# A change to a kernel

A Trainium2 kernel in raw Bass for eight cores. Each change is traced through the code before it is run; then its result is given, and at the end why.

## The inputs

From the reference program:

~~~python
kernel_name = 'mk_hybrid_d1_jaxref_1024_42e826'
~~~

The reference program's inputs, by name, type and shape, before any split over the cores:

~~~text
L0_attn_a_x: float32 [8, 2048, 1024]
L0_attn_a_gamma: float32 [1024]
L0_attn_a_beta: float32 [1024]
L0_attn_a_W_in: float32 [4096, 1024]
L0_attn_a_b_in: float32 [4096]
L0_attn_a_conv_w: float32 [2048, 15]
L0_attn_a_conv_b: float32 [2048]
L0_attn_a_W_x: float32 [96, 2048]
L0_attn_a_W_dt: float32 [2048, 64]
L0_attn_a_b_dt: float32 [2048]
L0_attn_a_A_log: float32 [2048, 16]
L0_attn_a_D_param: float32 [2048]
L0_attn_a_W_out: float32 [1024, 2048]
L0_attn_a_b_out: float32 [1024]
L0_attn_b_Wq: float32 [1024, 1024]
L0_attn_b_bq: float32 [1024]
L0_attn_b_Wk: float32 [1024, 1024]
L0_attn_b_bk: float32 [1024]
L0_attn_b_Wv: float32 [1024, 1024]
L0_attn_b_bv: float32 [1024]
L0_ffn_W1: float32 [4096, 1024]
L0_ffn_b1: float32 [4096]
L0_ffn_W2: float32 [1024, 4096]
L0_ffn_b2: float32 [1024]
L0_ffn_scale: float32 []
~~~

## The kernel

This version passes the check below. Parts that the changes do not touch are left out, as marked.

~~~python
import numpy as np
import contextlib
import ml_dtypes
import concourse.bass as bass
import concourse.mybir as mybir
from concourse.bass_utils import run_bass_kernel_spmd
F32 = mybir.dt.float32
BF16 = mybir.dt.bfloat16
AF = mybir.ActivationFunctionType
ALU = mybir.AluOpType
AX = mybir.AxisListType
L = 2048
D = 1024
# ... lines 14 to 16 left out
CH = ((0, 256), (256, 384), (640, 384), (1024, 384), (1408, 384), (1792, 256))
NCH = len(CH)
TOK = [t for _, t in CH]
NT = [t // 128 for _, t in CH]
TL = [t0 // 128 for t0, _ in CH]
# ... lines 22 to 27 stand in the diff
W_WO, W_W1, W_W2, W_QK, W_V = 0, (16, 104), (48, 136), 80, 96
# ... lines 29 to 330 stand in the diff
        return nc.dram_tensor(name, list(shape), dt, kind=kind).ap()
    hx = dram("x", [L, D])
# ... lines 333 to 339 left out
    h_Wz = dram("Wzp", [16, 128, 1024])
# ... lines 341 to 348 left out
    s_Wz = dram("s_Wz", [16, 128, 1024], BF16, kind="Internal")
    s_Wx = dram("s_Wx", [128, 16 * 96], BF16, kind="Internal")
    s_Wo = dram("s_Wo", [16, 128, 1024], BF16, kind="Internal")
# ... lines 352 to 360 left out
    def psum(name, shape, dt):
        return es.enter_context(nc.psum_tensor(name, list(shape), dt))
    def sem(name):
        return es.enter_context(nc.semaphore(name))
# ... lines 365 to 371 stand in the diff
    dg_mk = sem("dg_mk"); dg_st = sems("dg_st", 2); dg_ld = sems("dg_ld", 2); cv_mm = sem("cv_mm"); cv_ev = sem("cv_ev")
    db_mm = sem("db_mm"); wx_ld = sem("wx_ld"); db_ev = sem("db_ev"); row_st = sem("row_st"); bb_ld = sem("bb_ld"); bc_ld = sem("bc_ld")
    wz_ld = sems("wz_ld", 2); dt_mm = sem("dt_mm"); sp_act = sem("sp_act"); dl_add = sem("dl_add"); dx_mul = sem("dx_mul")
    bx_mul = sem("bx_mul"); da_exp = sem("da_exp"); ca_ld = sem("ca_ld"); sc_dve = sem("sc_dve"); ca_st = sem("ca_st")
    g_mul = sem("g_mul"); y_mm = sem("y_mm"); z_mm = sem("z_mm"); z_ev = sem("z_ev"); yd_add = sem("yd_add")
    yf_mul = sem("yf_mul")
    pw_ld = sems("pw_ld", NPW); pw_mm = sem("pw_mm"); xq_ld = sems("xq_ld", 3); xl_act = sem("xl_act")
    wo_mm = sem("wo_mm"); wo_ad = sem("wo_ad"); ln_ag = sem("ln_ag"); ln_xn = sem("ln_xn"); ln_rs = sem("ln_rs"); ln_tr = sem("ln_tr")
    ln_ev = sem("ln_ev"); lt_es = sem("lt_es"); lt_ld = sem("lt_ld"); lt_cp = sem("lt_cp")
    u_mm = sem("u_mm"); u_ev = sem("u_ev"); h_mm = sem("h_mm"); h_ev = sem("h_ev"); v_mm = sem("v_mm"); v_ev = sem("v_ev")
    o_mm = sem("o_mm"); o_ad = sem("o_ad"); out_st = sem("out_st")
    qk_ev = sem("qk_ev"); vv_mm = sem("vv_mm"); vv_ev = sem("vv_ev"); s_mm = sem("s_mm"); s_sub = sem("s_sub")
# ... lines 384 to 389 left out
    brow = sb("brow", [128, D], BF16)
# ... lines 391 to 414 left out
    xn_m = sb("xn_m", [128, 2, 8, TM], BF16)
# ... lines 416 to 418 left out
    dA = sb("dA", [128, 3, 4 * PT], F32)
    hall = sb("hall", [128, 3, 8 * PT], BF16)
    delta = sb("delta", [128, 2, TM], F32)
    lnt = sb("lnt", [128, TM], F32)
    dxb = sb("dxb", [128, TM], BF16)
# ... lines 424 to 433 left out
    pw = sb("pw", [128, NPW, 1024], BF16)
# ... lines 435 to 459 left out
    def bf(bank):
        return bank[:, :].bitcast(BF16)
    def segs(buf, n, t):
        return buf[:, 0:n * (t + 2)].rearrange("p (n t) -> p n t", n=n)
# ... lines 464 to 476 stand in the diff
            if name == "init":
                e.dma_start(out=eye[:, :], in_=h_eye).then_inc(c_ld, 16)
                e.dma_start(out=vec[:, :], in_=h_vec).then_inc(c_ld, 16)
                e.dma_start(out=sel[:, :, :], in_=h_sel).then_inc(c_ld, 16)
                e.dma_start(out=scl[:, :], in_=h_scale.broadcast_to((128, 1))).then_inc(c_ld, 16)
# ... lines 482 to 511 left out
            elif name == "diag_load":
# ... lines 513 to 516 left out
                e.wait_ge(cv_mm, k - 1)
# ... lines 518 to 526 stand in the diff
                p, = a
                e.wait_ge(db_ev, p + 1)
                e.dma_start(out=s_rows[p, :, 0:TOK[p]], in_=dtl[64:96, p % 2, 0:TOK[p]]).then_inc(row_st, 16)
            elif name in ("b_load", "c_load"):
# ... lines 531 to 538 left out
            elif name == "pw_load":
# ... lines 540 to 543 left out
                elif 16 <= i < 48 or 104 <= i < 136:
                    src, kind = s_W1[i - (16 if i < 48 else 104), :, :], "1"
                elif i < 80 or i >= 136:
                    src, kind = s_W2[i - (48 if i < 80 else 136), :, :], "2"
                elif i < 96:
                    src, kind = s_Wqk[i - 80, :, :], "q"
                else:
                    src, kind = s_Wv[i - 96, :, :], "v"
# ... lines 552 to 555 left out
                e.dma_start(out=pw[:, w % NPW, :], in_=src).then_inc(pw_ld[w % NPW], 16)
            elif name == "xq_load":
                q, j = a
                if q >= 1:
# ... lines 560 to 570 stand in the diff
                e.dma_start(out=E1s[0:4, f, :], in_=esr[1:9:2, 0, :]).then_inc(lt_ld, 16)
# ... lines 572 to 581 left out
    def pool_program(e):
        for name, *a in STEPS:
            if name == "init":
# ... lines 585 to 590 stand in the diff
                    e.dma_start(out=s_Wx, in_=h_Wx).then_inc(cs_x, 16)
                elif kind == "d":
                    e.dma_start(out=WdtT[:, :], in_=h_Wdt).then_inc(cs_d, 16)
                elif kind == "i":
# ... lines 595 to 601 stand in the diff
                    e.dma_start(out=s_W1[4 * i:4 * i + 4, :, :], in_=h_W1[4 * i:4 * i + 4, :, :]).then_inc(cs_1, 16)
                elif kind == "2":
                    e.dma_start(out=s_W2[4 * i:4 * i + 4, :, :], in_=h_W2[4 * i:4 * i + 4, :, :]).then_inc(cs_2, 16)
                elif kind == "q":
                    e.dma_start(out=s_Wqk[4 * i:4 * i + 4, :, :], in_=h_Wqk[4 * i:4 * i + 4, :, :]).then_inc(cs_q, 16)
# ... lines 607 to 614 stand in the diff
                    e.wait_ge(tl_sv, k - 15)
                e.tensor_copy(out=xinp[:, k % 2, 0:14], in_=tail[:, c, :]).then_inc(tl_hd, 1)
            elif name == "carry_ld":
# ... lines 618 to 626 left out
            elif name == "carry_st":
# ... lines 628 to 631 left out
                e.tensor_copy(out=carry[:, c, 8 * b:8 * b + 8].rearrange("p (n o) -> p n o", o=1), in_=segs(hall[:, h % 3, :], 8, t)[:, :, t + 1:t + 2]).then_inc(ca_st, 1)
    def tensor_program(e):
        convs = zs = 0
        for name, *a in STEPS:
# ... lines 636 to 643 stand in the diff
                elif p >= 1:
                    e.wait_ge(db_ev, p)
                for k in range(8):
# ... lines 647 to 654 stand in the diff
                else:
                    e.wait_ge(xi_ev, k)
                for kk in range(8):
                    mm = e.matmul(out=psF0[:, 0:t], lhsT=wxi[:, k % 2, kk * 128:(kk + 1) * 128], rhs=xn_m[:, p % 2, kk, 0:t],
# ... lines 659 to 666 stand in the diff
                    e.wait_ge(dg_mk, k + 1)
# ... lines 668 to 701 left out
            elif name == "z":
                g, = a
                p, t = g // 16, TOK[g // 16]
                e.wait_ge(wz_ld[g % 2], 16 * (g // 2 + 1))
                e.wait_ge(cv_ev, convs)
                if g >= 1:
                    e.wait_ge(z_ev, g)
                for kk in range(8):
# ... lines 710 to 713 left out
            elif name == "y":
# ... lines 715 to 719 left out
                for n in range(8):
                    mm = e.matmul(out=psY[:, 0:t], lhsT=eye[:, :], rhs=segs(hall[:, h % 3, :], 8, t)[:, n, 2:2 + t],
                                  start=(b == 0 and n == 0), stop=(b == 1 and n == 7))
                mm.then_inc(y_mm, 1)
            elif name == "wo":
# ... lines 725 to 732 stand in the diff
                for kk in range(2):
                    for j in range(n):
                        at = n * o + j
                        if kp == 0 and kk == 0 and at >= 4:
                            e.wait_ge(wo_ad, half_ix(q, 0, at - 4) + 1)
                        mm = e.matmul(out=psP[at % 4][:, :], lhsT=xcy[:, q % 2, 2 * kp + kk, j * 128:(j + 1) * 128],
                                      rhs=pw[:, w % NPW, kk * 512:(kk + 1) * 512], start=(kp == 0 and kk == 0), stop=False)
                mm.then_inc(pw_mm, 1)
                if kp == 7:
                    for j in range(n):
# ... lines 743 to 750 stand in the diff
                mm.then_inc(ln_tr, 1)
# ... lines 752 to 862 left out
            elif name == "av":
# ... lines 864 to 868 left out
                for ib in range(2):
                    for hl in range(8):
                        at = (hl // 2) * 128 + (hl % 2) * 64
# ... lines 872 to 876 left out
    def scalar_program(e):
        for name, *a in STEPS:
            if name == "init":
                e.wait_ge(c_ld, N_CONST)
                e.activation(out=vec[:, V_A:V_A + 256], in_=vec[:, V_A:V_A + 256], func=AF.Exp)
                e.drain()
# ... lines 883 to 890 stand in the diff
                e.activation(out=rs0[:, :], in_=rs0[:, :], func=AF.Exp, scale=-0.5)
                e.drain()
                e.activation(out=nr0[:, :], in_=nm0[:, i:i + 1], func=AF.Copy, scale=rs0[:, 0:1])
                e.activation(out=s1[:, i:i + 1], in_=rs0[:, 1:2], func=AF.Copy, bias=1.0)
                e.activation(out=s2[:, i:i + 1], in_=nm0[:, i:i + 1], func=AF.Copy, scale=rs0[:, 1:2])
# ... lines 896 to 903 stand in the diff
                for k in range(8):
                    o = e.activation(out=xn_m[:, p % 2, k, j * 128:(j + 1) * 128], in_=bf(psF0)[:, k * 128:(k + 1) * 128],
# ... lines 906 to 913 stand in the diff
                e.wait_ge(tl_hd, k + 1)
# ... lines 915 to 922 stand in the diff
                e.activation(out=xcy[:, p % 2, c, 0:t], in_=psF1[:, 0:t], func=AF.Silu, bias=col(V_CB, c)).then_inc(cv_ev, 1)
            elif name == "dbl_ev":
# ... lines 925 to 931 left out
            elif name == "sp":
# ... lines 933 to 936 left out
                    e.wait_ge(dl_add, g)
                e.activation(out=lnt[:, 0:t], in_=psF2[:, 0:t], func=AF.Abs, bias=col(V_BDT, c))
                if g >= 2:
                    e.wait_ge(dx_mul, g - 1)
                e.activation(out=delta[:, g % 2, 0:t], in_=psF2[:, 0:t], func=AF.Relu, bias=col(V_BDT, c))
                e.drain()
                e.activation(out=lnt[:, 0:t], in_=lnt[:, 0:t], func=AF.Exp, scale=-1.0)
# ... lines 944 to 963 stand in the diff
                e.wait_ge(z_mm, g + 1)
                if g >= 2:
                    e.wait_ge(yf_mul, g - 1)
                e.activation(out=sz[:, g % 2, 0:t], in_=psF1[:, 0:t], func=AF.Silu, bias=col(V_BIN, 16 + c)).then_inc(z_ev, 1)
# ... lines 968 to 1047 left out
    def vector_program(e):
# ... lines 1049 to 1051 left out
        for name, *a in STEPS:
# ... lines 1053 to 1071 left out
            elif name == "diag_mk":
# ... lines 1073 to 1076 left out
                e.tensor_mul(out=diag[:, k % 2, :, :],
# ... lines 1078 to 1085 stand in the diff
                e.drain()
# ... lines 1087 to 1175 left out
            elif name == "agg":
# ... lines 1177 to 1181 left out
                e.drain()
# ... lines 1183 to 1190 stand in the diff
                if q == 0 and j == 2 and s != 2:
                    e.wait_ge(lt_es, s // 2 + 1)
                e.tensor_scalar(out=xnB[:, i % 2, :], in0=xq[:, j, :], scalar1=nmu[:, j:j + 1], scalar2=rsd[:, j:j + 1],
                                op0=ALU.add, op1=ALU.mult).then_inc(ln_xn, 1)
            elif name == "smax":
                q, j = a
                i = 2 * TL[q] + j
                sc = psP[j % 2][:, :].rearrange("p (a k) -> p a k", a=8)
# ... lines 1199 to 1275 left out
~~~

## The check

Each version is built for the chip and then run in the instruction-level simulator with its race detector on. The run must end, and the outputs must be finite and agree with the reference within bounds. A version can fail by a data race, a semaphore race, a deadlock, NaN or inf, wrong values, a read of memory that it has not written, or a refusal by the build. The simulator fills memory that was never written with NaN and refuses most reads of bytes that still belong to an earlier tile.

## Change 1, to the kernel above

~~~diff
--- before.py
+++ after.py
@@ -22,6 +22,7 @@
 TM = max(TOK)
 PT = TM + 2
 UNITS = 16 * NCH
+CHUNK = [p for p in range(NCH) for _ in range(NT[p])]
 V_CB, V_DP, V_BIN, V_B1, V_BQ, V_BK, V_GAM, V_BET, V_CW, V_A, V_BDT, V_ONE = (
     0, 16, 32, 64, 96, 104, 112, 120, 128, 368, 624, 640)
 NVEC = 644
@@ -29,302 +30,274 @@
 W_ALL = 168
 NPW = 5
 CAST_I = (0, 1, 2, 4, 8, 12, 16)
-def pe_us(n):
-    return max(0.11, n * 0.25 / 512)
-FOLLOW = ("xi_load", "wx_load", "xi_ev", "diag_mk", "diag_st", "diag_load", "silu", "dbl_ev", "rows_st", "pw_load", "ln0_ev",
-          "u_ev", "gelu", "v_ev", "qk_ev", "vv_ev", "pt", "smax", "sexp", "ln_ev", "lora_cp", "at_add")
+N_CAST = {"o": 4, "1": 8, "2": 8, "q": 4, "v": 2}
+def ln_ix(q, s, j):
+    return 3 * TL[q] + (s - 1) * NT[q] + j
+LAT = 0.5
+SWITCH = 6.0
+def tile_us(n):
+    return max(0.12, n * 0.24 / 512)
 def schedule():
-    def front(p):
-        t = TOK[p]
-        for j in range(NT[p]):
-            yield 0, "x_load", TL[p] + j
-            yield 0, "ln0_stat", p, j
-            yield 0, "ln0_xn", p, j
-            yield 1.5, "ln0_tr", p, j
-            yield 0, "ln0_ev", p, j
-        yield 0, "front_from_here"
+    at, made, last, tiles = {}, [], {}, {}
+    def add(eng, us, due, name, *a, after=(), table=None, lands=LAT, bank=0):
+        key = (name,) + a
+        needs = [at[b] for b in after if b in at]
+        if name in last:
+            needs.append(last[name])
+        last[name] = at[key] = len(made)
+        made.append((eng, us, due, key, sorted(set(needs)), table, lands, bank))
+    base, span = [0.0], []
+    for p in range(NCH + 1):
+        dve = 25.0 * 16 * TOK[p] / 384 if p < NCH else 0.0
+        pe = 300.0 * TOK[p - 1] / 384 if p else 0.0
+        pe += 80.0 * TOK[p + 1] / 384 if p + 1 < NCH else 0.0
+        pe += 80.0 * TOK[p] / 384 if p < NCH else 0.0
+        span.append(max(dve, pe))
+        base.append(base[-1] + span[-1])
+    def front(p, t0, dt):
+        t, n = TOK[p], NT[p]
+        for j in range(n):
+            i = TL[p] + j
+            due = t0 + dt * 0.1 * j
+            if i:
+                add("SP", 0.05, due - 10, "x_load", i, after=[("ln0_tr", i - 1)], lands=4.0)
+            add("DVE", 2.3, due, "ln0_stat", i, after=[("init",), ("x_load", i), ("ln0_xn", i - 2)])
+            add("ACT", 2.7, due, "ln0_xn", i, after=[("ln0_stat", i)], table="E")
+            add("PE", 0.9, due, "ln0_tr", i, after=[("ln0_xn", i), ("ln0_ev", i - 1), ("dbl_ev", p - 1)])
+            add("ACT", 2.9, due, "ln0_ev", i, after=[("ln0_tr", i), ("z", 16 * (p - 1) - 1)])
         for c in range(17):
             k = 16 * p + c
+            due = t0 + dt * (0.1 * n + (1 - 0.1 * n) * c / 17)
             if c < 16:
-                yield 0, "head", p, c
-                yield 8 * pe_us(t), "xi", p, c
-                if c + 2 < 16:
-                    yield 0, "xi_load", k + 2
-                yield 0, "xi_ev", p, c
+                add("SP", 0.05, due - 20, "xi_load", k, after=[("xi", k - 2), ("xdbl", p - 1), ("cast", "i", max(i for i in range(6) if CAST_I[i] <= k % 16))], lands=3.5)
+                add("POOL", 0.4, due - 10, "head", k, after=[("init",), ("conv", k - 2), ("xi_ev", k - 16)])
+                add("PE", 8 * tile_us(t), due, "xi", k, after=[("xi_load", k), ("xi_ev", k - 1), ("ln0_ev", TL[p] + n - 1)])
+                add("ACT", 0.85, due, "xi_ev", k, after=[("xi", k), ("conv", k - 2), ("head", k)])
+            if c == 15:
+                add("SP", 0.05, due, "wx_load", p, after=[("xi", k), ("cast", "x", 0)], lands=4.0)
             if c >= 1:
-                yield 15 * pe_us(t), "conv", p, c - 1
-                if k + 1 < UNITS:
-                    if k + 1 < 16:
-                        yield 0, "diag_mk", k + 1
-                        yield 0, "diag_st", k + 1
-                    else:
-                        yield 0, "diag_load", k + 1
-                yield 0, "silu", p, c - 1
-            if c == 15:
-                yield 0, "wx_load", p
-        yield 16 * pe_us(t), "xdbl", p
-        if p + 1 < NCH:
-            yield 0, "xi_load", 16 * p + 16
-            yield 0, "xi_load", 16 * p + 17
-        yield 0, "dbl_ev", p
-        yield 0, "rows_st", p
-    def weights(q, first, n):
-        for w in range(168 * q + first, 168 * q + first + n):
-            if w + NPW < 168 * NCH:
-                yield 0, "pw_load", w + NPW
-    def layer_norm(q, s):
-        n = NT[q]
-        yield 0, "agg", q, s
-        yield "lag", 1.0
-        yield 0, "ln_rstd", q, s
-        for j in range(min(n, 2)):
-            yield 0, "ln_xn", q, s, j
-            if q == 0 and j == 0 and s != 2:
-                yield 0, "lora_es", s // 2
-                yield 0, "lora_ld", s // 2
-        yield "lag", 3.5
+                k -= 1
+                if k < 16:
+                    add("DVE", 2.2, due - 10, "diag_mk", k, after=[("init",), ("conv", k - 2), ("diag_st", k - 2)])
+                    add("SP", 0.05, due - 9, "diag_st", k, after=[("diag_mk", k)], lands=4.5)
+                else:
+                    add("SP", 0.05, due - 20, "diag_load", k, after=[("conv", k - 2), ("diag_st", k - 16)], lands=5.0)
+                add("PE", 15 * tile_us(t), due, "conv", k, after=[("xi_ev", k), ("head", k), ("diag_mk", k), ("diag_load", k), ("silu", k - 1)], bank=1)
+                add("ACT", 0.6, due, "silu", k, after=[("conv", k), ("wo", p - 2, 1, 7)], table="S", bank=-1)
+        due = t0 + dt
+        add("PE", 16 * tile_us(t), due, "xdbl", p, after=[("silu", 16 * p + 15), ("wx_load", p)])
+        add("ACT", 0.55, due, "dbl_ev", p, after=[("xdbl", p)])
+        add("SP", 0.05, due, "rows_st", p, after=[("dbl_ev", p)], lands=3.0)
+    def scan(p, t0, dt):
+        t = TOK[p]
+        for s in range(32):
+            h = 32 * p + s
+            g, b = h // 2, h % 2
+            due = t0 + dt * s / 32
+            hs = dt / 32
+            if b == 0:
+                add("PE", 0.35, due - 2.2 * hs, "dt", g, after=[("dbl_ev", p), ("sp", g - 1), ("cast", "d", 0), ("zero",)])
+                add("ACT", 2.4 * t / 384 + 0.3, due - 2.0 * hs, "sp", g, after=[("dt", g), ("delta", g - 1), ("dxb", g - 2), ("exps", 4 * g - 5)], table="E")
+                add("DVE", t * 0.0013 + 0.08, due - 1.3 * hs, "delta", g, after=[("sp", g)])
+                add("DVE", t * 0.0013 + 0.05, due - 1.2 * hs, "dxb", g, after=[("delta", g), ("dbx", h - 1)])
+                add("SP", 0.05, due - 3 * hs, "z_load", g, after=[("z", g - 2), ("cast", "z", g // 4 if g < 16 else -1)], lands=3.5)
+            for r in range(2):
+                add("ACT", t * 0.0054 + 0.1, due + (r - 1.4) * hs / 2, "exps", 2 * h + r, after=[("delta", g), ("scan", 2 * h + r - 3)], table="E")
+            if s == 0:
+                add("SP", 0.3, due, "b_load", p, after=[("rows_st", p), ("dbx", h - 1)], lands=9.0)
+                add("SP", 0.3, due, "c_load", p, after=[("rows_st", p), ("gall", h - 1)], lands=9.0)
+            add("DVE", t * 0.00449 + 0.05, due - 0.6 * hs, "dbx", h, after=[("dxb", g), ("y", h - 3), ("b_load", p)])
+            add("POOL", 0.35, due - 0.6 * hs, "carry_ld", h, after=[("y", h - 3), ("carry_st", h - 32), ("zero",)])
+            for r in range(2):
+                add("DVE", t * 0.00865 + 0.08, due + r * hs / 2, "scan", 2 * h + r, after=[("exps", 2 * h + r), ("dbx", h), ("carry_ld", h)])
+            add("POOL", 0.5, due + hs / 2, "carry_st", h, after=[("scan", 2 * h + 1)])
+            add("DVE", t * 0.00449 + 0.05, due + 1.4 * hs, "gall", h, after=[("carry_st", h), ("c_load", p)])
+            add("PE", 8 * tile_us(t), due + 1.4 * hs, "y", h, after=[("gall", h), ("gate_b", g - 1)])
+            if b == 1:
+                add("PE", 8 * tile_us(t), due + 0.5 * hs, "z", g, after=[("z_load", g), ("gate_b", g - 2)], bank=1)
+                add("ACT", 0.6, due + hs, "z_ev", g, after=[("z", g), ("gate_b", g - 2)], table="S", bank=-1)
+                add("DVE", t * 0.0014 + 0.08, due + 2.2 * hs, "gate_a", g, after=[("y", h)])
+                add("DVE", t * 0.0013 + 0.08, due + 2.3 * hs, "gate_b", g, after=[("gate_a", g), ("z_ev", g)])
+    def post(q, t0, dt):
+        t, n = TOK[q], NT[q]
+        c5, ct = tile_us(512), tile_us(t)
+        one = 2 * n * c5
+        whole = 16 * one + 2 * n * c5 + 2 * (8 * ct + 288 * ct + 32 * ct + 32 * one + 4 * n * c5) + 128 * ct + 8 * one + 2 * n * c5 + 4.5 * n + 3 * n + 75
+        now = [0.0]
+        def due(us, lag=0.0):
+            now[0] += us + lag
+            return t0 + dt * (now[0] - us) / whole
+        def load(w, d):
+            i = w % W_ALL
+            kind = "o" if i < 16 else "q" if 80 <= i < 96 else "v" if 96 <= i < 104 else "1" if i < 48 or 104 <= i < 136 else "2"
+            add("SP", 0.05, d - 12, "pw_load", w, after=[tiles.get(w - NPW), ("cast", kind, N_CAST[kind] - 1)], lands=3.5)
+        def norm(s, adds):
+            d = due(0, 4.0)
+            add("DVE", 0.9, d, "agg", q, s, after=adds)
+            add("ACT", 0.8, d, "ln_rstd", q, s, after=[("agg", q, s)], table="E")
+            for j in range(n):
+                i = ln_ix(q, s, j)
+                add("DVE", 0.85, d, "ln_xn", q, s, j, i, after=[("ln_rstd", q, s), ("ln_tr", i - 2), ("lora_es", s // 2)])
+                at[("ln_xn", i)] = at[("ln_xn", q, s, j, i)]
+                if q == 0 and j == 0 and s != 2:
+                    add("ACT", 2.3, d, "lora_es", s // 2, after=[("ln_xn", i), ("brow",)])
+                    add("SP", 1.0, d, "lora_ld", s // 2, after=[("lora_es", s // 2), ("zero",)], lands=6.0)
+                d = due(0.9, 4.0 if j == 0 else 1.0)
+                add("PE", 0.9, d, "ln_tr", q, s, j, i, after=[("ln_xn", i)])
+                at[("ln_tr", i)] = at[("ln_tr", q, s, j, i)]
+                add("ACT", 1.05, d, "ln_ev", q, s, j, after=[("ln_tr", i)])
+                if q == 0 and j == 0 and s != 2:
+                    add("ACT", 1.2, d, "lora_cp", s // 2, after=[("ln_ev", q, s, j)])
+            due(0, 2.0)
+        def ffn(f):
+            d = due(8 * ct)
+            add("PE", 8 * ct, d, "u", q, f, after=[("ln_ev", q, 1 + 2 * f, n - 1), ("lora_cp", f)])
+            add("ACT", 2.3, d, "u_ev", q, f, after=[("u", q, f)])
+            due(0, 3.0)
+            for c in range(32):
+                d, w = due(9 * ct), W_ALL * q + W_W1[f] + c
+                load(w, d)
+                tiles[w] = ("w1", q, f, c)
+                add("PE", 9 * ct, d, "w1", q, f, c, after=[("pw_load", w), ("u_ev", q, f), ("gelu", q, f, c - 4), ("lora_ld", f)])
+                add("ACT", 0.6, d + 2, "gelu", q, f, c, after=[("w1", q, f, c)], table="G")
+            d = due(32 * ct, 2.0)
+            add("PE", 32 * ct, d, "v", q, f, after=[("gelu", q, f, 31)])
+            add("ACT", 0.6, d, "v_ev", q, f, after=[("v", q, f)])
+            for o in range(2):
+                for kp in range(16):
+                    us = one + (2 * n * c5 if kp == 15 else 0)
+                    d, w = due(us), W_ALL * q + W_W2[f] + 16 * o + kp
+                    load(w, d)
+                    ends = [("o_add", q, f, 0, n * o + j - 4) for j in range(n) if n * o + j >= 4] if kp == 0 and o else []
+                    tiles[w] = ("w2", q, f, o, kp)
+                    add("PE", us, d, "w2", q, f, o, kp, after=[("pw_load", w), ("gelu", q, f, 31)] + ends + [("v_ev", q, f)] * (o == 1 or kp == 15 or n == 4))
+                d = due(0, 3.0)
+                for j in range(n):
+                    add("DVE", 0.7, d, "o_add", q, f, o, j, after=[("w2", q, f, o, 15)])
+                    if f == 0:
+                        add("DVE", 0.7, d + 2, "o_stat", q, f, o, j, after=[("o_add", q, f, o, j)])
+                    elif o == 1:
+                        add("SP", 0.05, d, "out", q, j, after=[("o_add", q, f, o, j)], lands=3.5)
         for j in range(n):
-            yield 1.1, "ln_tr", q, s, j
-            yield 0, "ln_ev", q, s, j
-            if q == 0 and j == 0 and s != 2:
-                yield 0, "lora_cp", s // 2
-            if j + 2 < n:
-                yield 0, "ln_xn", q, s, j + 2
-                yield "lag", 2.0
-        yield "lag", 1.5
-    def ffn(q, f):
-        t, n = TOK[q], NT[q]
-        yield 8 * pe_us(t), "u", q, f
-        yield 0, "u_ev", q, f
-        yield "lag", 2.0
-        for c in range(32):
-            yield 9 * pe_us(t), "w1", q, f, c
-            yield from weights(q, W_W1[f] + c, 1)
-            yield 0, "gelu", q, f, c
-        yield "lag", 1.5
-        yield 32 * pe_us(t), "v", q, f
-        yield 0, "v_ev", q, f
-        for o in range(2):
-            for kp in range(16):
-                yield 2 * n * pe_us(512) + (2 * n * pe_us(512) if kp == 15 else 0), "w2", q, f, o, kp
-                yield from weights(q, W_W2[f] + o * 16 + kp, 1)
-            yield "lag", 2.0
-            for j in range(n):
-                yield 0, "o_add", q, f, o, j
-                if f == 1 and o == 1:
-                    yield 0, "out", q, j
-            if o == 0:
-                yield "lag", 2.0
-            if f == 0:
-                for j in range(n):
-                    yield 0, "o_stat", q, f, o, j
-    def post(q):
-        t, n = TOK[q], NT[q]
+            add("SP", 0.05, t0 - 20, "xq_load", q, j, after=[("out", q - 1, NT[q - 1] - 1)], lands=4.5)
         for j in range(n):
-            yield 0, "xq_load", q, j
-        for j in range(n):
-            yield 0, "xl", q, j
+            add("ACT", 1.25, t0 + 5, "xl", q, j, after=[("xq_load", q, j), ("ln0_xn", TL[q] + j)])
         for o in range(2):
             for kp in range(8):
-                yield 2 * n * pe_us(512) + (n * pe_us(512) if kp == 7 else 0), "wo", q, o, kp
-                yield from weights(q, W_WO + o * 8 + kp, 1)
-            yield "lag", 2.0
+                us = one + (n * c5 if kp == 7 else 0)
+                d, w = due(us), W_ALL * q + W_WO + 8 * o + kp
+                load(w, d)
+                ends = [("wo_add", q, 0, n * o + j - 4) for j in range(n) if n * o + j >= 4] if kp == 0 and o else []
+                ends += [("o_add", q - 1, 1, 1, NT[q - 1] - 1)] if kp == 0 and o == 0 else []
+                tiles[w] = ("wo", q, o, kp)
+                add("PE", us, d, "wo", q, o, kp, after=[("pw_load", w), ("gate_b", 16 * q + 2 * kp + 1), ("brow",)] + ends)
+            d = due(0, 3.0)
             for j in range(n):
-                yield 0, "wo_add", q, o, j
-            if o == 0:
-                yield "lag", 2.0
-            for j in range(n):
-                yield 0, "wo_stat", q, o, j
-        yield 0, "front_may_start"
-        yield "lag", 2.0
-        yield from layer_norm(q, 1)
-        yield 0, "no_front"
-        yield from ffn(q, 0)
-        yield 0, "front_again"
-        yield "lag", 2.0
-        yield from layer_norm(q, 2)
+                add("DVE", 0.7, d, "wo_add", q, o, j, after=[("wo", q, o, 7), ("xl", q, j)])
+                add("DVE", 0.7, d + 2, "wo_stat", q, o, j, after=[("wo_add", q, o, j)])
+        norm(1, [("wo_stat", q, 1, n - 1)])
+        ffn(0)
+        norm(2, [("o_stat", q, 0, 1, n - 1)])
         for i in range(16):
-            yield 8 * pe_us(t), "qk", q, i
-            yield from weights(q, W_QK + i, 1)
-            yield 0, "qk_ev", q, i
+            d, w = due(8 * ct), W_ALL * q + W_QK + i
+            load(w, d)
+            tiles[w] = ("qk", q, i)
+            add("PE", 8 * ct, d, "qk", q, i, after=[("pw_load", w), ("ln_ev", q, 2, n - 1), ("qk_ev", q, i - 4)])
+            add("ACT", 0.6, d, "qk_ev", q, i, after=[("qk", q, i)])
         for o in range(2):
             for kp in range(4):
-                yield 2 * n * pe_us(512) + (n * pe_us(512) if kp == 3 else 0), "vv", q, o, kp
-                yield from weights(q, W_V + o * 4 + kp, 1)
+                us = one + (n * c5 if kp == 3 else 0)
+                d, w = due(us), W_ALL * q + W_V + 4 * o + kp
+                load(w, d)
+                ends = [("vv_ev", q, 0, n * o + j - 4) for j in range(n) if n * o + j >= 4] if kp == 0 and o else []
+                tiles[w] = ("vv", q, o, kp)
+                add("PE", us, d, "vv", q, o, kp, after=[("pw_load", w), ("qk_ev", q, 15)] + ends)
             for j in range(n):
-                yield 0, "vv_ev", q, o, j
-        yield "lag", 2.0
-        for j in range(2 * n + 2):
-            if j < 2 * n:
-                yield 1.0, "sc", q, j
-                yield 0, "smax", q, j
-                yield 0, "sexp", q, j
-            if 1 <= j <= 2 * n:
-                yield 0, "snrm", q, j - 1
-                yield "lag", 1.0
-                yield 0.5, "sT", q, j - 1
-                yield 0, "pt", q, j - 1
-            if j >= 2:
-                yield 1.0, "av", q, j - 2
-                yield 0, "at_add", q, j - 2
-            yield "lag", 2.5
-        for j in range(n):
-            yield 0, "at_stat", q, j
-        yield from layer_norm(q, 3)
-        yield 0, "no_front"
-        yield from ffn(q, 1)
-        yield 0, "front_again"
-    yield "x_load", 0
-    yield "init",
-    for c in range(6):
-        yield "cast", "i", c
-    yield "cast", "x", 0
-    yield "cast", "d", 0
-    for c in range(4):
-        yield "cast", "z", c
-    first = [tuple(step) for _, *step in front(0) if step[0] != "front_from_here"]
-    for step in first[1:]:
-        if step == ("head", 0, 0):
-            yield "xi_load", 0
-            yield "xi_load", 1
-            yield "diag_mk", 0
-            yield "diag_st", 0
-            yield "diag_mk", 1
-            yield "diag_st", 1
-        if step == ("xi", 0, 4):
-            yield "zero",
-        if step == ("xi", 0, 12):
-            yield "brow",
-        yield step
-    yield "z_load", 0
-    yield "z_load", 1
-    yield "b_load", 0
-    yield "c_load", 0
-    yield "dt", 0
-    yield "sp", 0
-    yield "delta", 0
-    yield "dxb", 0
-    yield "exps", 0
-    yield "carry_ld", 0
-    yield "dbx", 0
-    casts = [("o", i) for i in range(4)] + [("1", i) for i in range(8)] + [("2", i) for i in range(8)] + [
-        ("q", i) for i in range(4)] + [("v", i) for i in range(2)]
-    for p in range(NCH + 1):
-        scans = p < NCH
-        st = {"now": 0.0, "post_ok": 0.0, "front_ok": p == 0, "front_may": p == 0, "ln0": True}
-        posts = post(p - 1) if p >= 1 else iter(())
-        fronts = front(p + 1) if p + 1 < NCH else iter(())
-        total = sum(s[0] for s in (post(p - 1) if p >= 1 else ()) if s[0] != "lag")
-        total += sum(s[0] for s in (front(p + 1) if p + 1 < NCH else ()))
-        half_us = max(total / 30, 13.5 * TOK[p] / 384 - 2.3) if scans else 1e9
-        held = {"f": None, "p": None, "f_end": False, "p_end": False}
-        def take(which):
-            if held[which] is None and not held[which + "_end"]:
-                held[which] = next(posts if which == "p" else fronts, None)
-                held[which + "_end"] = held[which] is None
-            return held[which]
-        def fill(until, with_post=True, front_quota=0):
-            quota = front_quota
-            for which in ("f", "p"):
-                while (nxt := take(which)) and nxt[0] == 0 and nxt[1] in FOLLOW and (which == "f" or with_post):
-                    held[which] = None
-                    yield tuple(nxt[1:])
-            while st["now"] < until:
-                f = take("f")
-                if f and f[1] == "front_from_here":
-                    if not st["front_ok"]:
-                        f = None
-                    else:
-                        held["f"] = None
-                        continue
-                if f and not st["front_may"] and not f[1].startswith(("x_load", "ln0")):
-                    f = None
-                s = take("p") if with_post else None
-                if s and s[0] == "lag":
-                    st["post_ok"] = st["now"] + s[1]
-                    held["p"] = None
-                    continue
-                if s and s[1] in ("front_may_start", "no_front", "front_again"):
-                    if s[1] == "front_may_start":
-                        st["front_ok"] = True
-                    st["front_may"] = s[1] != "no_front" and st["front_ok"]
-                    held["p"] = None
-                    continue
-                late = s and st["now"] < st["post_ok"]
-                if f and (quota > 0 or not s or late):
-                    held["f"] = None
-                    st["now"] += f[0]
-                    quota -= f[0]
-                    yield tuple(f[1:])
-                elif s and not late:
-                    held["p"] = None
-                    st["now"] += s[0]
-                    yield tuple(s[1:])
-                elif s:
-                    st["now"] = min(until, st["post_ok"])
-                else:
-                    break
-            for which in ("f", "p"):
-                while (nxt := take(which)) and nxt[0] == 0 and nxt[1] in FOLLOW and (which == "f" or with_post):
-                    held[which] = None
-                    yield tuple(nxt[1:])
-            st["now"] = max(st["now"], until) if until < 1e8 else st["now"]
-        for s in range(32) if scans else ():
-            h = 32 * p + s
-            g, b = h // 2, h % 2
-            at = s * half_us
-            more, next_unit = h + 1 < 2 * UNITS, g + 1 < UNITS
-            if b == 0 and next_unit:
-                yield "dt", g + 1
-            if b == 1 and next_unit:
-                yield "delta", g + 1
-            yield "scan", 2 * h
-            if more:
-                yield "carry_ld", h + 1
-            if h >= 1:
-                yield "gall", h - 1
-                if s == 0:
-                    yield "c_load", p
-            if p == 0 and casts:
-                yield "cast", *casts.pop(0)
-            yield from fill(at + 0.25 * half_us, s >= 1, 4.0 if st["front_may"] else 1.5)
-            if h >= 1:
-                yield "y", h - 1
-            if more:
-                yield "exps", h + 1
-            if b == 0 and next_unit:
-                yield "sp", g + 1
-            yield "scan", 2 * h + 1
-            yield "carry_st", h
-            if b == 1 and next_unit:
-                yield "dxb", g + 1
-            yield from fill(at + 0.5 * half_us, s >= 1, 0)
-            if more:
-                yield "dbx", h + 1
-            if s == 30 and p + 1 < NCH:
-                yield "b_load", p + 1
-            if b == 0 and g >= 1:
-                yield "gate_a", g - 1
-            yield from fill(at + 0.75 * half_us, s >= 1, 0)
-            if b == 0 and g >= 1:
-                yield "gate_b", g - 1
-            if b == 0:
-                yield "z", g
-                if g + 2 < UNITS:
-                    yield "z_load", g + 2
-                yield "z_ev", g
-            yield from fill(at + half_us, s >= 1, 0)
-        if not scans:
-            yield "gall", 2 * UNITS - 1
-            yield "y", 2 * UNITS - 1
-            yield "gate_a", UNITS - 1
-            yield "gate_b", UNITS - 1
-        st["front_ok"] = st["front_may"] = True
-        yield from fill(1e9)
-        for cast in casts:
-            yield "cast", *cast
-        casts = []
-STEPS = list(schedule())
+                add("ACT", 0.62, d, "vv_ev", q, o, j, after=[("vv", q, o, 3)])
+        for j in range(2 * n):
+            d = due(2.5, 4.0)
+            add("PE", 1.0, d, "sc", q, j, after=[("vv_ev", q, 1, n - 1), ("smax", q, j - 2)])
+            add("DVE", 1.6, d, "smax", q, j, after=[("sc", q, j), ("sexp", q, j - 1)])
+            add("ACT", 0.65, d, "sexp", q, j, after=[("smax", q, j), ("sT", q, j - 2)], table="E")
+            add("DVE", 1.8, d, "snrm", q, j, after=[("sexp", q, j)])
+            add("PE", 0.55, d, "sT", q, j, after=[("snrm", q, j), ("pt", q, j - 1)])
+            add("ACT", 0.62, d, "pt", q, j, after=[("sT", q, j), ("av", q, j - 2)])
+            add("PE", 1.0, d, "av", q, j, after=[("pt", q, j), ("at_add", q, j - 1)])
+            add("DVE", 0.7, d, "at_add", q, j, after=[("av", q, j)])
+            if j % 2 == 1:
+                add("DVE", 1.4, d + 2, "at_stat", q, j // 2, after=[("at_add", q, j)])
+        norm(3, [("at_stat", q, n - 1)])
+        ffn(1)
+    head = 130.0
+    add("SP", 0.05, -400, "x_load", 0, lands=5.0)
+    add("SP", 0.3, -399, "init", lands=5.0)
+    for i in range(6):
+        add("POOL", 0.6, -390 + i, "cast", "i", i, after=[("init",), ("x_load", 0)], lands=3.0 + 5.0 * CAST_I[i + 1])
+    add("POOL", 0.6, -350, "cast", "x", 0, lands=30.0)
+    add("POOL", 0.6, -349, "cast", "d", 0, lands=30.0)
+    for i in range(4):
+        add("POOL", 0.6, -100 + 20 * i, "cast", "z", i, after=[("xi", 3 * i + 3)], lands=20.0)
+    add("DVE", 13.0, -head + 30, "zero", after=[("init",), ("diag_mk", 3)])
+    front(0, -head, head)
+    scan(0, base[0], span[0])
+    add("DVE", 6.5, -20, "brow", after=[("zero",)])
+    n = 0
+    for kind in ("o", "1", "2", "q", "v"):
+        for i in range(N_CAST[kind]):
+            add("POOL", 0.6, span[0] * n / 28, "cast", kind, i, after=[("dt", min(15, n // 2 + 1))], lands=16.0)
+            n += 1
+    front(1, span[0] * 0.15, span[0] * 0.75)
+    for p in range(1, NCH + 1):
+        if p < NCH:
+            scan(p, base[p], span[p])
+        post(p - 1, base[p], span[p])
+        if p + 1 < NCH:
+            front(p + 1, base[p] + span[p] * 0.12, span[p] * 0.76)
+    n = len(made)
+    users, missing, soonest = [[] for _ in made], [0] * n, [-1000.0] * n
+    for i, step in enumerate(made):
+        missing[i] = len(step[4])
+        for b in step[4]:
+            users[b].append(i)
+    open_steps = {eng: [] for eng in ("PE", "DVE", "ACT", "POOL", "SP")}
+    for i in range(n):
+        if not missing[i]:
+            open_steps[made[i][0]].append(i)
+    free = {eng: -500.0 for eng in open_steps}
+    loaded, bank_free, order = "E", -500.0, []
+    while len(order) < n:
+        begin = {}
+        for eng, todo in open_steps.items():
+            for i in todo:
+                t0 = max(free[eng], soonest[i], bank_free if made[i][7] == 1 else -1e9)
+                if t0 < 1e9:
+                    begin[eng] = min(begin.get(eng, 1e9), t0)
+        eng = min(begin, key=lambda e: begin[e])
+        now = begin[eng]
+        pick, rank = None, None
+        for i in open_steps[eng]:
+            _, us, due, _, _, table, lands, bank = made[i]
+            if max(soonest[i], bank_free if bank == 1 else -1e9) <= now:
+                r = due + (SWITCH if table and table != loaded else 0.0)
+                if pick is None or r < rank:
+                    pick, rank = i, r
+        _, us, due, key, _, table, lands, bank = made[pick]
+        open_steps[eng].remove(pick)
+        end = now + us
+        if table and table != loaded:
+            end, loaded = end + 1.3, table
+        if bank:
+            bank_free = 1e10 if bank == 1 else end + LAT
+        free[eng] = end
+        order.append((now, key))
+        for u in users[pick]:
+            soonest[u] = max(soonest[u], end + (lands if made[u][0] != eng else 0.0))
+            missing[u] -= 1
+            if not missing[u]:
+                open_steps[made[u][0]].append(u)
+    return order
+MODEL = schedule()
+STEPS = [key for _, key in MODEL]
 def build_program():
     nc = bass.Bass("TRN2", target_bir_lowering=False)
     def dram(name, shape, dt=F32, kind="ExternalInput"):
@@ -365,7 +338,7 @@
     def sems(name, n):
         return [sem(name + str(i)) for i in range(n)]
     c_ld = sem("c_ld"); a_neg = sem("a_neg"); ini = sem("ini"); b_spl = sem("b_spl"); b_row = sem("b_row")
-    cs_x = sem("cs_x"); cs_d = sem("cs_d"); cs_i = sems("cs_i", 6); cs_z = sem("cs_z"); cs_o = sem("cs_o"); cs_1 = sem("cs_1")
+    cs_x = sem("cs_x"); cs_d = sem("cs_d"); cs_i = sems("cs_i", 6); cs_z = sems("cs_z", 4); cs_o = sem("cs_o"); cs_1 = sem("cs_1")
     cs_2 = sem("cs_2"); cs_q = sem("cs_q"); cs_v = sem("cs_v")
     x_ld = sem("x_ld"); l0_st = sem("l0_st"); l0_xn = sem("l0_xn"); l0_tr = sem("l0_tr"); l0_ev = sem("l0_ev")
     wi_ld = sems("wi_ld", 2); xi_mm = sem("xi_mm"); xi_ev = sem("xi_ev"); tl_hd = sem("tl_hd"); tl_sv = sem("tl_sv")
@@ -464,13 +437,10 @@
     def col(at, i=0):
         return vec[:, at + i:at + i + 1]
     N_CONST = 16 * 5
-    N_CAST = {"o": 4, "1": 8, "2": 8, "q": 4, "v": 2}
     def half_ix(q, o, j):
         return 2 * TL[q] + o * NT[q] + j
     def ffn_ix(q, f, o, j):
         return 4 * TL[q] + 2 * f * NT[q] + o * NT[q] + j
-    def ln_ix(q, s, j):
-        return 3 * TL[q] + (s - 1) * NT[q] + j
     def sync_program(e):
         casts = {"o": cs_o, "1": cs_1, "2": cs_2, "q": cs_q, "v": cs_v}
         for name, *a in STEPS:
@@ -518,9 +488,9 @@
                 e.dma_start(out=diag[:, k % 2, :, :].rearrange("p k j -> p (k j)"), in_=s_diag[k % 16, :, :]).then_inc(dg_ld[k % 2], 16)
             elif name == "z_load":
                 g, = a
-                if g < 2:
-                    e.wait_ge(cs_z, 16 * 4)
-                else:
+                if g < 16 and g % 4 == 0:
+                    e.wait_ge(cs_z[g // 4], 16)
+                if g >= 2:
                     e.wait_ge(z_mm, g - 1)
                 e.dma_start(out=wz[:, g % 2, :], in_=s_Wz[g % 16, :, :]).then_inc(wz_ld[g % 2], 16)
             elif name == "rows_st":
@@ -560,11 +530,6 @@
                     e.wait_ge(out_st, 16 * TL[q])
                 i = TL[q] + j
                 e.dma_start(out=xq[:, j, :], in_=hx[i * 128:(i + 1) * 128, :]).then_inc(xq_ld[j], 16)
-                if i == 0:
-                    for w in range(NPW):
-                        if w == 0:
-                            e.wait_ge(cs_o, 16 * N_CAST["o"])
-                        e.dma_start(out=pw[:, w, :], in_=s_Wo[w, :, :]).then_inc(pw_ld[w], 16)
             elif name == "lora_ld":
                 f, = a
                 e.wait_ge(lt_es, f + 1)
@@ -585,6 +550,8 @@
                 e.memset(carry[:, :, :], 0.0)
                 e.memset(tail[:, :, :], 0.0)
                 e.drain()
+                e.wait_ge(c_ld, N_CONST)
+                e.wait_ge(x_ld, 16)
             elif name == "cast":
                 kind, i = a
                 if kind == "x":
@@ -595,7 +562,7 @@
                     c0, c1 = CAST_I[i], CAST_I[i + 1]
                     e.dma_start(out=s_Wi[c0:c1, :, :], in_=h_Wi[c0:c1, :, :]).then_inc(cs_i[i], 16)
                 elif kind == "z":
-                    e.dma_start(out=s_Wz[4 * i:4 * i + 4, :, :], in_=h_Wz[4 * i:4 * i + 4, :, :]).then_inc(cs_z, 16)
+                    e.dma_start(out=s_Wz[4 * i:4 * i + 4, :, :], in_=h_Wz[4 * i:4 * i + 4, :, :]).then_inc(cs_z[i], 16)
                 elif kind == "o":
                     e.dma_start(out=s_Wo[4 * i:4 * i + 4, :, :], in_=h_Wo[4 * i:4 * i + 4, :, :]).then_inc(cs_o, 16)
                 elif kind == "1":
@@ -607,8 +574,8 @@
                 else:
                     e.dma_start(out=s_Wv[4 * i:4 * i + 4, :, :], in_=h_Wv[4 * i:4 * i + 4, :, :]).then_inc(cs_v, 16)
             elif name == "head":
-                p, c = a
-                k = 16 * p + c
+                k, = a
+                p, c = k // 16, k % 16
                 if k >= 2:
                     e.wait_ge(cv_mm, k - 1)
                 if p >= 1:
@@ -636,8 +603,9 @@
             if name == "init":
                 e.wait_ge(c_ld, N_CONST)
             elif name == "ln0_tr":
-                p, j = a
-                i = TL[p] + j
+                i, = a
+                p = CHUNK[i]
+                j = i - TL[p]
                 e.wait_ge(l0_xn, i + 1)
                 if j >= 1:
                     e.wait_ge(l0_ev, i)
@@ -647,8 +615,8 @@
                     mm = e.transpose(out=bf(psF0)[:, k * 128:(k + 1) * 128], in_=bf(xt)[:, k * 128:(k + 1) * 128], identity=eye[:, :])
                 mm.then_inc(l0_tr, 1)
             elif name == "xi":
-                p, c = a
-                k, t = 16 * p + c, TOK[p]
+                k, = a
+                p, c, t = k // 16, k % 16, TOK[k // 16]
                 e.wait_ge(wi_ld[k % 2], 16 * (k // 2 + 1))
                 if c == 0:
                     e.wait_ge(l0_ev, TL[p] + NT[p])
@@ -659,8 +627,8 @@
                                   start=(kk == 0), stop=(kk == 7))
                 mm.then_inc(xi_mm, 1)
             elif name == "conv":
-                p, c = a
-                k, t = 16 * p + c, TOK[p]
+                k, = a
+                p, c, t = k // 16, k % 16, TOK[k // 16]
                 e.wait_ge(xi_ev, k + 1)
                 e.wait_ge(tl_hd, k + 1)
                 if k < 16:
@@ -725,8 +693,9 @@
                 q, o, kp = a
                 w, n = W_ALL * q + W_WO + 8 * o + kp, NT[q]
                 e.wait_ge(pw_ld[w % NPW], 16 * (w // NPW + 1))
+                if o == 0:
+                    e.wait_ge(yf_mul, 16 * q + 2 * kp + 2)
                 if kp == 0 and o == 0:
-                    e.wait_ge(yf_mul, 16 * (q + 1))
                     e.wait_ge(b_row, 48)
                     if q >= 1:
                         e.wait_ge(o_ad, 4 * TL[q])
@@ -743,8 +712,7 @@
                         e.matmul(out=psP[(n * o + j) % 4][:, :], lhsT=sel[:, 0, :], rhs=brow[:, o * 512:(o + 1) * 512],
                                  start=False, stop=True).then_inc(wo_mm, 1)
             elif name == "ln_tr":
-                q, s, j = a
-                i = ln_ix(q, s, j)
+                q, s, j, i = a
                 e.wait_ge(ln_xn, i + 1)
                 for k in range(8):
                     mm = e.transpose(out=bf(psP[j])[:, k * 128:(k + 1) * 128], in_=xnB[:, i % 2, k * 128:(k + 1) * 128], identity=eye[:, :])
@@ -883,8 +851,7 @@
                 e.mul(vec[:, V_A:V_A + 256], vec[:, V_A:V_A + 256], -1.0)
                 e.drain()
             elif name == "ln0_xn":
-                p, j = a
-                i = TL[p] + j
+                i, = a
                 e.wait_ge(l0_st, i + 1)
                 e.activation(out=rs0[:, :], in_=v20[:, i % 2, :], func=AF.Ln)
                 e.drain()
@@ -896,8 +863,9 @@
                 e.drain()
                 e.activation(out=bf(xt)[:, 0:D], in_=xt[:, :], func=AF.Identity, scale=rs0[:, 0:1], bias=nr0[:, :]).then_inc(l0_xn, 1)
             elif name == "ln0_ev":
-                p, j = a
-                i = TL[p] + j
+                i, = a
+                p = CHUNK[i]
+                j = i - TL[p]
                 e.wait_ge(l0_tr, i + 1)
                 if j == 0 and p >= 2:
                     e.wait_ge(z_mm, 16 * (p - 1))
@@ -906,8 +874,8 @@
                                      func=AF.Identity, scale=col(V_GAM, k), bias=col(V_BET, k))
                 o.then_inc(l0_ev, 1)
             elif name == "xi_ev":
-                p, c = a
-                k, t = 16 * p + c, TOK[p]
+                k, = a
+                p, c, t = k // 16, k % 16, TOK[k // 16]
                 e.wait_ge(xi_mm, k + 1)
                 if k >= 2:
                     e.wait_ge(cv_mm, k - 1)
@@ -915,8 +883,8 @@
                 e.activation(out=tail[:, c, :], in_=psF0[:, t - 14:t], func=AF.Identity, bias=col(V_BIN, c)).then_inc(tl_sv, 1)
                 e.activation(out=xinp[:, k % 2, 14:14 + t], in_=psF0[:, 0:t], func=AF.Identity, bias=col(V_BIN, c)).then_inc(xi_ev, 1)
             elif name == "silu":
-                p, c = a
-                k, t = 16 * p + c, TOK[p]
+                k, = a
+                p, c, t = k // 16, k % 16, TOK[k // 16]
                 e.wait_ge(cv_mm, k + 1)
                 if c == 0 and p >= 2:
                     e.wait_ge(wo_mm, 2 * (TL[p - 2] + NT[p - 2]))
@@ -944,20 +912,18 @@
                 e.drain()
                 e.activation(out=lnt[:, 0:t], in_=lnt[:, 0:t], func=AF.Ln, bias=1.0).then_inc(sp_act, 1)
             elif name == "exps":
-                h, = a
-                g, b, t = h // 2, h % 2, TOK[h // 32]
+                grp, = a
+                g, t = grp // 4, TOK[grp // 64]
                 e.wait_ge(dl_add, g + 1)
-                for r in range(2):
-                    grp = 2 * h + r
-                    if grp >= 3:
-                        e.wait_ge(sc_dve, grp - 2)
-                    seg = segs(dA[:, grp % 3, :], 4, t)
-                    if grp % 64 < 3:
-                        e.memzero(seg[:, :, 0:2])
-                    for n in range(4):
-                        o = e.activation(out=seg[:, n, 2:2 + t], in_=delta[:, g % 2, 0:t], func=AF.Exp,
-                                         scale=col(V_A, 16 * (g % 16) + 8 * b + 4 * r + n))
-                    o.then_inc(da_exp, 1)
+                if grp >= 3:
+                    e.wait_ge(sc_dve, grp - 2)
+                seg = segs(dA[:, grp % 3, :], 4, t)
+                if grp % 64 < 3:
+                    e.memzero(seg[:, :, 0:2])
+                for n in range(4):
+                    o = e.activation(out=seg[:, n, 2:2 + t], in_=delta[:, g % 2, 0:t], func=AF.Exp,
+                                     scale=col(V_A, 16 * (g % 16) + 4 * (grp % 4) + n))
+                o.then_inc(da_exp, 1)
             elif name == "z_ev":
                 g, = a
                 t, c = TOK[g // 16], g % 16
@@ -1078,8 +1044,7 @@
                              in0=vec[:, V_CW + KC * k:V_CW + KC * (k + 1)].rearrange("p (k o) -> p k o", o=1).to_broadcast((128, KC, 128)),
                              in1=eye[:, :].rearrange("p (o j) -> p o j", o=1).to_broadcast((128, KC, 128))).then_inc(dg_mk, 1)
             elif name == "ln0_stat":
-                p, j = a
-                i = TL[p] + j
+                i, = a
                 e.wait_ge(x_ld, 16 * (i + 1))
                 bn(st0[:, 0:6], xt[:, 0:512])
                 bn(st0[:, 6:12], xt[:, 512:1024])
@@ -1183,8 +1148,7 @@
                 e.tensor_scalar(out=nmu[:, 0:n], in0=mvp[:, 0:n, 0], scalar1=-1.0, scalar2=None, op0=ALU.mult)
                 e.tensor_scalar(out=vpe[:, 0:n], in0=mvp[:, 0:n, 1], scalar1=EPS, scalar2=None, op0=ALU.add).then_inc(ln_ag, 1)
             elif name == "ln_xn":
-                q, s, j = a
-                i = ln_ix(q, s, j)
+                q, s, j, i = a
                 e.wait_ge(ln_rs, 3 * q + s)
                 if i >= 2:
                     e.wait_ge(ln_tr, i - 1)
~~~

### Trace

1. The hunks in order:
- `CHUNK` is added (tile index to chunk). `N_CAST` and `ln_ix` move to module level.
- `schedule()` becomes a greedy list scheduler over modelled dependencies. `STEPS` is its keys.
- `cs_z` becomes four semaphores.
- `z_load` waits on `cs_z[g // 4]`.
- `xq_load` loses the preload of five `pw` slots.
- Pool `init` waits on `c_ld` and `x_ld`.
- The z cast increments `cs_z[i]`.
- `head`, `xi`, `conv`, `xi_ev`, `silu` take `k`; the `ln0_*` steps take `i`; `ln_tr`, `ln_xn` take `q, s, j, i`.
- `wo` waits `yf_mul` per `kp`.
- `exps` takes one group, touching one `dA` slot.

2. Arguments. `CHUNK` has 2, 3, 3, 3, 3, 2 entries, 16 in all, so i=0 gives p=0, j=0; i=2 gives p=1, j=0; i=15 gives p=5, j=1. These agree with `TL[p] + j`. `k // 16, k % 16` inverts `16 * p + c`. The keys `("ln_xn", q, s, j, i)` unpack into four names. `at_stat` gets `j // 2` for odd j, so 0..n-1. Names and arities agree wherever a consumer is printed.

3. `exps`: grp = 4g + 2b + r, so `grp // 4` = g, `grp // 64` = h // 32, and `4 * (grp % 4)` = 8b + 4r. For grp=0, 70 and 383 the slots are 0, 1, 2; the wait `sc_dve, grp - 2` is the scan of grp-3, the previous user of the slot. Groups 64, 65, 66 use slots 1, 2, 0, so each slot's padding is rezeroed when `t` changes. This closes.

4. Can the new order deadlock? Every engine walks `STEPS`; a step enters only after its `needs` have been picked, and `last[name]` keeps each name in order, so semaphore counts keep their meaning. The danger is a dependency dropped by `if b in at`, because its key is added later. z casts name `("xi", 3 * i + 3)` before `front(0)` exists, so it is dropped; the printed cast code has no such wait, so this changes only placement. `zero` names `("diag_mk", 3)` before it exists; likewise dropped. `("xq_load", 0, j)` has no producer, and the code waits only for `q >= 1`. `front(2)` names `("wo", 0, 1, 7)`, and `post(0)` was called just before it. `scan(1)` follows `front(1)`, so `rows_st` and `dbl_ev` are known. No needed key is lost in the printed part.

5. Is anything picked before `init`? At -500 SP has `x_load 0` (due -400), `init` (due -399) and the dependency-free `xq_load` 0, 0 (due about -20). The first two win in that order. Pool's `x_ld` wait for 16 is therefore fed by a DMA ahead of it, and `x_load 1` waits for `ln0_tr 0`, so one increment of 16 meets it. `c_ld` is awaited at its full 80. This closes.

6. Bank psF1. `conv` and `z` set `bank_free` to 1e10 until `silu` or `z_ev` is picked, so `STEPS` alternates pairs. `z` waits `cv_ev, convs` and `z_ev, g`; both producers precede it. Can the scheduler stick with conv(p, 0) holding the bank while `silu` needs `wo` of p-2? `ln0_ev` of p needs z 16(p-1)-1, so every z of p-2 precedes conv(p, 0), and the bank rule puts its `z_ev` there too. The remaining scan and `wo` work of p-2 needs no psF1. It closes.

7. psF0 and `xn_m`. `ln0_tr` waits `l0_ev, i`, or `db_ev, p` at j=0; `xi` at c=0 waits `l0_ev, TL[p] + NT[p]`, later `xi_ev, k`. `xn_m[p % 2]` is rewritten only after `z_mm` reaches 16(p-1). All have modelled predecessors.

8. Early `wo`. kp reads xcy chunks 2kp and 2kp+1; `yf_mul` at 16q+2kp+2 means gate_b 16q+2kp+1 has finished. kp=0 gives 2 and kp=7 gives 16 for q=0. o=1 has no such wait but follows kp=7 of o=0 on PE. The psP banks stay open across the gates; could another user enter? kp=0 waits `o_ad, 4 * TL[q]`, the whole of q-1, and later psP users follow `wo_add`. Matmuls for psF and psY between them address other tensors; the Trainium skill's PSUM page says a first matmul clears bits only over its own bank, so a partial sum there survives. `silu` of q+2 waits for `wo_mm` before overwriting xcy.

9. `wo` at n=3, o=1 uses at=3, 4, 5: banks 3, 0, 1, with `half_ix(q, 0, at - 4) + 1` for banks 0 and 1, and the model names those `wo_add` steps. It closes.

10. z weights. g=0, 4, 8, 12 wait for their own quarter; g=1..3 follow g=0 on the same SP queue, so the quarter has landed. Each `cs_z[i]` gets exactly 16, which matches the DMA page's rule that only the full count means all data landed. `z_mm, g - 1` frees the slot, and g=16 onward rereads complete data. Now g=2 and g=3 no longer wait for all casts, nor do they need to. It closes.

11. `pw` slots 0..4. The removed block waited for `cs_o` and loaded w=0..4. Now `load(w)` creates `pw_load` for w=0..4 with `("cast", "o", 3)` as predecessor. The table contains "o", and the old version already sent w=5..15 through this path. The target `pw[:, w % NPW, :]` and `pw_ld[w % NPW]` give the same increments, so `wo` waits 16 for w=0..4 and 32 at w=5. Lines 540 to 543 and 552 to 555 are left out; a slot wait there would be trivially met for w<5, unless written in a way that w<5 breaks.

12. Scan pipeline. `sp g` waits `dl_add, g` and `dx_mul, g - 1`; the model has delta g-1 and dxb g-2, plus exps 4g-5, the last reader of that delta slot, on the same engine. `carry_ld` and `dbx` follow y h-3, matching three `hall` slots; `gall` follows `carry_st`. The vector bodies are left out. Adjacent delta and dxb also stood at g=0 in the old order.

13. dtl at p % 2: could `dbl_ev` of p overwrite rows still read by dt of p-2? `silu` (c=0) waits `wo_mm` of p-2, which follows `yf_mul` of gate 15 of p-2, hence all its dt. ACT therefore passes only later. It closes.

14. LoRA and norms. xnB reuse is guarded by `ln_tr, i - 1`. For q=0 n=2, so `j == 2` never fires; lora_es reads slot 0, and slot 0's next writer, i=2, comes after w1, which follows `lora_ld`. The `lora_cp` waits are left out; its model names only `ln_ev`.

15. Semaphores grow by three. The printed declarations stay well under the 256 that the Trainium skill's overview gives per core. New operands are absent apart from regrouped ones.

16. Weighing: no printed wait lacks an earlier producer, and no slot loses its guard. The riskiest access is the early `wo` read of xcy, closed by `e.wait_ge(yf_mul, 16 * q + 2 * kp + 2)`. Residual risk is a hidden wait that the model does not name, which would show as a deadlock, or scratch reuse under the new order, a race. The forecast is a pass.

Verdict before the run: it passes the check (chance of passing: 72 in 100).

### Result

The version failed with a data race.

~~~text
RaceCondition: Single-core race (core 0)
READ(xn_m) without proper synchronization with prior op WRITE(xn_m) which is Activation instruction #25, but this READ is only synchronized with Activation instructions through #23.
Prior Instruction I-21800 : ACT Activation out=[dt.bfloat16@xn_m_set+128:[[6144, 128], [1, 128]]] in=[dt.bfloat16@psF0_set:[[1024, 128], [1, 128]], dt.float32@vec_sb_set+120:[[644, 128], [1, 1]], dt.float32@vec_sb_set+112:[[644, 128], [1, 1]], 0] func=ActivationFunctionType.Identity 
Current Instruction I-4524 :  PE Matmult out=[dt.float32@psF1_set:[[512, 128], [1, 256]]] in=[dt.bfloat16@xn_m_set:[[6144, 128], [1, 256]], dt.bfloat16@wz_set:[[2048, 128], [1, 128]]] start_tensor_calc=True stop_tensor_calc=False tile_size=(128, 128) tile_position=(0, 0) 
~~~

## Trying a fix

The PE matmul reads `xn_m` slot 0, 256 columns, with weights from `wz` slot 0, into psF1: a `z` of chunk 0 with even g. `z` 2 needs `gate_b` 0, so this is likely `z` 0. The ACT write at offset 128 is `ln0_ev` for tile 1, k=0. It is ACT #25; the PE has synchronized only through #23. In the new `scan`, `z` names `z_load` and `gate_b` g-2 only, nothing from the front of p. PE idles early, so the scheduler may place `z` 0 before `xi` 0, whose wait `e.wait_ge(l0_ev, TL[p] + NT[p])` used to cover it. `cv_ev, convs` with no conv yet is no guard. The old order emitted all of `front` first. A repair must restore that order for every chunk. Naming `("dbl_ev", p)`, as `dt` does, puts `xi` and its wait ahead on PE.

~~~diff
--- before.py
+++ after.py
@@ -115,5 +115,5 @@
             add("PE", 8 * tile_us(t), due + 1.4 * hs, "y", h, after=[("gall", h), ("gate_b", g - 1)])
             if b == 1:
-                add("PE", 8 * tile_us(t), due + 0.5 * hs, "z", g, after=[("z_load", g), ("gate_b", g - 2)], bank=1)
+                add("PE", 8 * tile_us(t), due + 0.5 * hs, "z", g, after=[("z_load", g), ("gate_b", g - 2), ("dbl_ev", p)], bank=1)
                 add("ACT", 0.6, due + hs, "z_ev", g, after=[("z", g), ("gate_b", g - 2)], table="S", bank=-1)
                 add("DVE", t * 0.0014 + 0.08, due + 2.2 * hs, "gate_a", g, after=[("y", h)])
~~~

`front(p)` is always added before `scan(p)`, so the key exists. `dbl_ev` p follows `xdbl`, the convs and `xi` 16p, whose full `l0_ev` wait then precedes every `z` of p on PE. No cycle arises: that front needs only `z` steps of earlier chunks. No count or buffer changes. The whole order is recomputed, however, and a second missing dependency in left-out bodies, such as scratch or diag slot reuse, could now show. Chance of passing: 77 in 100.

The patched version failed with a data race.

~~~text
RaceCondition: Single-core race (core 0)
WRITE(delta) without proper synchronization with prior op READ(delta) which is Activation instruction #115, but this WRITE is only synchronized with Activation instructions through #111.
Prior Instruction I-21954 : ACT Activation out=[dt.float32@dA_set+776:[[4632, 128], [1, 256]]] in=[dt.float32@delta_set:[[768, 128], [1, 256]], 0, dt.float32@vec_sb_set+383:[[644, 128], [1, 1]], 0] func=ActivationFunctionType.Exp  update:S[da_exp]++1
Current Instruction I-21982 : ACT Activation out=[dt.float32@delta_set:[[768, 128], [1, 256]]] in=[dt.float32@psF2_set:[[512, 128], [1, 256]], dt.float32@vec_sb_set+626:[[644, 128], [1, 1]], 1, 0] func=ActivationFunctionType.Relu 
~~~

### A second try, on top of the first

The first fault is gone; this one it hid. The READ is the last activation of `exps` group 3: 383 = 368 + 15 is unit 0, n=3, and dA offset 776 = 3*258 + 2. The WRITE is the Relu of `sp` 2 (bias 626 = 624 + 2) into the same `delta` slot 0. Both are ACT, so queue order alone is not accepted. The old order ran `exps` of unit 0 before `sp` 1, so the wait for `delta` 1 covered them. Now `sp` 1 may precede group 3, and neither `dl_add, g` nor `dx_mul, g - 1` covers it. `sp` g needs all four groups of g-2: `da_exp` at 4*(g-1). The same slip is likely at `dxb`: its DVE write over `dbx` h-1's read lost the scans formerly between them, so scan 2h-1 is named again.

~~~diff
--- before.py
+++ after.py
@@ -100,5 +100,5 @@
                 add("ACT", 2.4 * t / 384 + 0.3, due - 2.0 * hs, "sp", g, after=[("dt", g), ("delta", g - 1), ("dxb", g - 2), ("exps", 4 * g - 5)], table="E")
                 add("DVE", t * 0.0013 + 0.08, due - 1.3 * hs, "delta", g, after=[("sp", g)])
-                add("DVE", t * 0.0013 + 0.05, due - 1.2 * hs, "dxb", g, after=[("delta", g), ("dbx", h - 1)])
+                add("DVE", t * 0.0013 + 0.05, due - 1.2 * hs, "dxb", g, after=[("delta", g), ("dbx", h - 1), ("scan", 2 * h - 1)])
                 add("SP", 0.05, due - 3 * hs, "z_load", g, after=[("z", g - 2), ("cast", "z", g // 4 if g < 16 else -1)], lands=3.5)
             for r in range(2):
@@ -907,4 +907,5 @@
                 if g >= 2:
                     e.wait_ge(dx_mul, g - 1)
+                    e.wait_ge(da_exp, 4 * (g - 1))
                 e.activation(out=delta[:, g % 2, 0:t], in_=psF2[:, 0:t], func=AF.Relu, bias=col(V_BDT, c))
                 e.drain()
~~~

The model already places `exps` 4g-5 before `sp` g, and each group adds one to `da_exp`, so at g=2 the wait for 4 is met by earlier ACT work and cannot deadlock. Scan 2h-1 needs nothing from unit g, so the added edge makes no cycle. What remains is another same-engine reuse in left-out vector or scalar bodies that relied on the old order; two hidden faults already make that a real possibility. Chance of passing: 60 in 100.

The patched version passed the check.

The run confirms that both reported races are gone; no chip run was made. For `z` the patch adds more order than needed: it gives up overlap of `z` with the rest of its chunk's front. "A repair must restore that order" is false, since `ln0_ev` before `z`, with its semaphore wait, suffices. The `da_exp` wait is exact: count 4(g-1) is reached when the last group of unit g-2 completes. Whether a chip would need it is not shown, since both accesses are on ACT and only the check reported them. That the old wait for `delta` 1 covered `exps` of unit 0 rests on the wait of `delta` for `sp`, which stands in left-out lines. The `dxb` edge guessed at left-out lines, and no run tested it alone.

## Why change 1 failed

Engines order only through semaphores, as the Trainium skill's architecture page says; an engine's program order carries an earlier wait forward. Before the change, `xi 0`'s wait and sixteen convs stood ahead of `z 0`, so a chip could now read `xn_m` before `ln0_ev` has written it (not run).

The second rule: on one engine too, the check wants a wait that covers the read, or an explicit drain, between one compute instruction's read of a slot and another's rewrite, as for these two activations. Before the change, `exps` of unit 0 stood ahead of `sp 1`, so that the wait of `sp 2` for `delta` 1 supplied it.

The trace in hindsight. Step 7 went wrong: it checked `xn_m` for `xi` and for the rewrite, then closed with "All have modelled predecessors". It never asked whether `z`, the other reader, has `ln0_ev` before it. The printed wait on `z_mm, 16 * (p - 1)`, which the step itself cites, shows that `z` reads `xn_m`.

Step 4 noticed the dropped `("xi", 3 * i + 3)` and dismissed it as "this changes only placement". Placement was the protection: that key would have held `z 0` behind `xi 3`, so "No needed key is lost in the printed part" is false. Step 6 went through the psF1 waits of `z` and never tried the case with no conv before it.

Step 12 let "on the same engine" stand as the guard of the `delta` slot between `exps` 4g-5 and `sp g`. The second message shows that it is none; the patched version waits on `da_exp` there. Both faults contradict step 16's "no slot loses its guard".

Step 5 misdates `xq_load`: its due time is `t0 - 20` with `t0 = base[1]` near 267, so about 247, not -20. Its conclusion stands.

To carry over. When a hand-written step order is replaced by a scheduler, list every reader of each buffer. Check that its edges, direct or through other steps, reach the writer, and that a semaphore wait or, on the same engine, an explicit drain covers the writer, in the reader or in an earlier step on the reader's engine. Check likewise that a wait or, on the same engine, an explicit drain covers the reader before the next write; between two compute instructions this check wants one of them even on the same engine, as for `exps` and `sp`. Try the first trip above all, where absent keys are dropped and running counts are 0.
